# A change to a kernel

A Trainium2 kernel in raw Bass for eight cores. Each change is traced through the code before it is run; then its result is given, and at the end why.

## The inputs

The reference program's inputs, by name, type and shape, before any split over the cores:

~~~text
L0_attn_hidden_states: float32 [4, 512, 512]
L0_attn_Wq: float32 [512, 512]
L0_attn_Wkv: float32 [512, 32]
L0_attn_Wo: float32 [512, 512]
L0_ffn_route_w: float32 [8, 512]
L0_ffn_A: float32 [8, 16, 512]
L0_ffn_Bw: float32 [8, 512, 16]
L1_attn_w_qkv: float32 [1536, 512]
L1_attn_b_qkv: float32 [1536]
L1_attn_w_out: float32 [512, 512]
L1_attn_b_out: float32 [512]
L1_ffn_W_base: float32 [512, 512]
L1_ffn_b_base: float32 [512]
L1_ffn_lora_A: float32 [16, 8, 512]
L1_ffn_lora_B: float32 [16, 512, 8]
L1_ffn_router_W: float32 [16, 512]
L1_ffn_router_b: float32 [16]
L1_ffn_domain_prior: float32 [16]
L1_ffn_active: int32 [4]
~~~

## The kernel

This version passes the check below. Parts that the changes do not touch are left out, as marked.

~~~python
from contextlib import ExitStack
import numpy as np
import concourse.bass as bass
from concourse import mybir
F32 = mybir.dt.float32
F32R = mybir.dt.float32r
BF16 = mybir.dt.bfloat16
I32 = mybir.dt.int32
ALU = mybir.AluOpType
ACT = mybir.ActivationFunctionType
AX = mybir.AxisListType
CORES = 8
P = 128
BATCH, SEQ, D = 4, 512, 512
SHARERS = CORES // BATCH
KC = D // P
QT = SEQ // P
OWN = P // SHARERS
OWN_SEQ = SEQ // SHARERS
OT = OWN_SEQ // P
HEADS, HD = 32, 16
E0, R0 = 8, 16
E1, A1, R1 = 16, 4, 8
Z1 = A1 * R1
EPS = 1e-5
MASKED = -1e30
SCORE_SCALE = HD ** -0.5
RSQRT_MAGIC = 1597463007.0
SIGN_BIT = -2.0 ** 31
UH = 4
UNITS = HEADS // UH
CH = P // HD
CHUNKS = HEADS // CH
STACKS = 3
# ... lines 35 to 37 left out
KV_COLS = V0 + HD
GATED = E0 * R0 + E0
PICKED = Z1 + A1
GROUPS = [(0, 1), (2, 3)]
OWN_GROUPS = [(0,), (1,)]
OTHERS = {"s": "select", "p": "pick", "c": "cut", "k": "project", "n": "rest"}
START_ORDER = "AABsABBAAAcBBpABkB"
MIDDLE_ORDER = "nAABABABBAAABBABABAABABABABBABkB"
LAST_ORDER = "nAABABABABABBAB"
BUSY = {("b_", "T", 0): 6, ("c_", "T", 0): 6, ("c_", "T", 2): 10, ("c_", "z", 0): 8, ("c_", "z", 2): 2,
# ... lines 48 to 50 left out
def merged(steps, groups, order):
    at = {g: iter(steps) for g in "AB"}
    for g in order:
        if g in at:
            yield next(at[g]), groups["AB".index(g)]
        else:
            yield (OTHERS[g], ""), ()
def steps_of(tag, names):
    return [(tag, n) for n in names]
class Attention:
    def __init__(self, tag, own_k, width, groups, half, pieces, views, done_with, first):
        self.first = first
        self.tag, self.own_k, self.width, self.half = tag, own_k, width, half
        self.queries = width * QT
        self.rows = self.queries // P
# ... lines 66 to 76 left out
        self.at = {item: i for i, item in enumerate(order)}
        self.max_at = {item: i for i, item in enumerate(x for x in order if x[0] == "A")}
    def keys(self, g):
        qt = self.groups[g][0]
        return (qt + 1) * P * (QT // self.rows)
# ... lines 82 to 86 left out
ATT1 = Attention(
    "h_", True, OWN,
    [(0, (0, 1)), (0, (2, 3))] + [(1, (j,)) for j in range(UH)], 4,
    [(kt, (0, 1, 2, 3)) for kt in range(QT)],
    (2, 2, 4, 4), (1, 2, 3, 4), 7)
def macaron(nc, w, out):
    ctx = ExitStack()
    def sb(name, shape, dt=F32, c=ctx):
        return c.enter_context(nc.sbuf_tensor(name, shape, dt))
    def ps(name, shape, dt=F32):
        return ctx.enter_context(nc.psum_tensor(name, shape, dt))
    def sem(name):
        return ctx.enter_context(nc.semaphore(name))
    def sems(tag, names):
        return {n: sem(tag + n) for n in names.split()}
    def split(name, shape, c=ctx):
        return sb(name + "_high", shape, F32R, c), sb(name + "_low", shape, F32R, c)
    def dram(name, shape):
        return nc.dram_tensor(name, shape, F32, kind="Internal").ap()
    with ctx:
# ... lines 107 to 133 left out
        def shared(first, then):
            made = []
            sizes = [sum(4 * int(np.prod(s[1:])) for _, s, _ in each) for each in (first, then)]
            with ExitStack() as c:
                made.append([sb(n, s, t, c) for n, s, t in first])
            with ExitStack() as c:
                made.append([sb(n, s, t, c) for n, s, t in then])
            sb(first[0][0] + "_place", [P, max(sizes) // 4])
            return made
        def pair(name, shape):
            return [(name + "_high", shape, F32R), (name + "_low", shape, F32R)]
# ... lines 145 to 147 left out
        (q_parts0,), (q_parts1, k_parts1) = shared([("q_parts0", [P, 4, SEQ], F32R)],
                                                   [("q_parts1", [P, 4, OWN_SEQ], F32R), ("k_parts1", [P, 4, SEQ], F32R)])
        (xhat,), (oT, den) = shared([("xhat", [P, QT, D], F32)], [("oT", [P, 2, SEQ], F32), ("den", [P, 2, SEQ], F32)])
        (xT, wh, whT), probs = shared([("xT", [P, KC, SEQ], F32), ("wh", [P, QT, E0 * R0], F32), ("whT", [P, QT, P], F32)],
                                      [("probs0", [P, UH, SEQ], F32), ("probs1", [P, UH, SEQ - P], F32)])
        (k_all, kv_first, vv0), (vv1,) = shared(
            [("k_all", [P, SEQ], F32R), ("kv_first", [KV_COLS, SEQ], F32R), ("vv0", [P, QT, HD, 2], F32)],
            [("vv1", [P, QT, HEADS, HD, 2], F32)])
        (q0, kv0, o0), kv1 = shared([("w_q0", full, F32), ("w_kv0", [P, KC, KV_COLS], F32), ("w_o0", full, F32)],
                                    pair("w_v1", full) + pair("w_k1", full))
        w_v1, w_k1 = kv1[0:2], kv1[2:4]
        half_w = [P, KC, D // 2]
        first, then = shared(
            pair("w_q0", full) + pair("w_kv0", [P, KC, KV_COLS])
            + [(f"Qs0_{i}", [P, UH, SEQ], F32R) for i in range(STACKS)] + pair("w_o0", full)
            + [("staged", half_w, F32)] + pair("cut", half_w),
            pair("w_base", full) + [("gap", [P, D + P], F32)]
            + [(f"Qs1_{i}", [P, UH, OWN_SEQ], F32R) for i in range(STACKS)]
            + [(f"Ks1_{i}", [P, UH, SEQ], F32R) for i in range(STACKS)] + pair("w_q1", full))
        w_q0, w_kv0, Qs0, w_o0, staged, cut = first[0:2], first[2:4], first[4:7], first[7:9], first[9], first[10:12]
        w_base, Qs1, Ks1, w_q1 = then[0:2], then[3:6], then[6:9], then[9:11]
        w_o1 = w_v1
        act_i, act_f, act_n = sb("act_i", [P, A1], I32), sb("act_f", [P, A1]), sb("act_n", [P, A1])
        row_i, row_f = sb("row_i", [P, 2], I32), sb("row_f", [P, 2])
        rank_i, rank_f = sb("rank_i", [P, R1], I32), sb("rank_f", [P, R1])
        iota_i, part_i, part_f = sb("iota_i", [P, E0], I32), sb("part_i", [P, 1], I32), sb("part_f", [P, 1])
        sel_e, sel_r, sel_er = sb("sel_e", [P, A1]), sb("sel_r", [P, R1]), sb("sel_er", [P, A1, R1])
        sel_e16 = sb("sel_e16", [E1, A1])
        (lora_a, lora_b), (o_raw,) = shared([("lora_a", [P, D], F32), ("lora_b", [P, D], F32)], [("o_raw", [P, 2, SEQ], F32)])
        (rout,), (wzT,) = shared([("rout", [E1, D], F32)], [("wzT", [Z1 + 1, QT, P], F32)])
        rb, prior, lprior = sb("rb", [E1, 1]), sb("prior", [E1, 1]), sb("lprior", [E1, 1])
        bias_bc, ones16 = sb("bias_bc", [E1, P]), sb("ones16", [E1, P])
        Y = [ps(f"Y{t}", [P, 512]) for t in range(QT)]
        pS = [ps(f"S{i}", [P, 2, 512]) for i in range(2)]
        Z = [pS[t // 2][:, t % 2, :] for t in range(QT)]
        turning, pO = Y[0:3], Y[3]
        spread_q = {"m_": dram("spread_q0", (CHUNKS, 2 + 2 * HD, CH, SEQ)),
                    "h_": dram("spread_q1", (CHUNKS, 2 + 2 * HD, CH, OWN_SEQ))}
        spread_k = dram("spread_k", (CHUNKS, 2 * HD, CH, SEQ))
        inv_dram = {"m_": dram("inv0", (CHUNKS, CH, SEQ)), "h_": dram("inv1", (CHUNKS, CH, OWN_SEQ))}
        cut_dram = {n: dram(n + "_cut", (2, P, KC, D)) for n in ("w_q1", "w_o1")}
        got_x = [sem(f"got_x{t}") for t in range(QT)]
        got_raw0 = [sem("got_" + n) for n in ("wkv0", "wq0", "wo0")]
        got_ffn0, got_key_rows, got_pos, got_rows, got_raw1, got_bias = (
            sem(n) for n in ("got_ffn0", "got_key_rows", "got_pos", "got_rows", "got_raw1", "got_bias"))
        iotas, made_masks, zeroed, rounded, keys_in = (
            sem(n) for n in ("iotas", "made_masks", "zeroed", "rounded", "keys_in"))
        high0, low0, masks, s_pick, prior_log, picked, pick_read, pick_low = (
            sem(n) for n in ("high0", "low0", "masks", "s_pick", "prior_log", "picked", "pick_read", "pick_low"))
        got_staged, split1, cut_stored = sem("got_staged"), sem("split1"), sem("cut_stored")
        cut_in = {n: sem(n + "_in") for n in cut_dram}
        zeroed1, keys1_in, ones_in, own_in, stored = (
            sem(n) for n in ("zeroed1", "keys1_in", "ones_in", "own_in", "stored"))
        ln_names = "s_ln xhat xt_ready xt_high "
        F = {"a_": sems("ab_", ln_names + "up_done s_gate wh_done wt_ready wt_done y_ready x_done"),
             "c_": sems("cd_", ln_names + "xt_low z_ready s_gate s_mix lg_done ex_done wz_done wt_ready wt_done y_ready x_done"),
             "p_": sems("pq_", ln_names + "xt_low v_ready v_done")}
        F.update({"b_": F["a_"], "d_": F["c_"], "q_": F["p_"]})
        def nth(tag, t):
            return t + 1 + (QT if tag in ("b_", "d_", "q_") else 0)
        AT = {}
        for at in (ATT0, ATT1):
            s = sems(at.tag, "proj hi_done lo_done ready bank_read s_split max_split rows_out max_in s_ready exp_done pv_done o_done "
                             "gathered inverted inv_out inv_in norm_done s_norm out_done x_done " + ("s_bias" if at.own_k else "kv_in v_in v_ready v_read"))
            s["spread_out"] = [sem(f"{at.tag}spread_out{i}") for i in range(2)]
            s["loaded"] = [sem(f"{at.tag}loaded{i}") for i in range(STACKS)]
            s["packed"] = [sem(f"{at.tag}packed{i}") for i in range(2)]
            AT[at.tag] = s
        HEAD0 = [("Q", 0), ("K", 0)] + [("Q", c) for c in range(1, CHUNKS)]
        HEAD1 = [(kind, c) for c in range(CHUNKS) for kind in "KQ"]
        BANKS0 = [Z[0], Z[3], Z[1], Z[2], Y[3]]
        BANKS1 = [Z[0], Z[2], Z[1], Z[3], Y[3]]
        START = steps_of("a_", FFN0) + steps_of("p_", ("ln", "T"))
        MIDDLE = [("m_", "out")] + steps_of("b_", FFN0) + steps_of("c_", FFN1) + steps_of("q_", ("ln", "T", "V"))
        LAST = [("h_", "out")] + steps_of("d_", FFN1)
        TURNS = len(turning)
        EARLY_KEYS = (0, 2)
        EARLY = 2
        def tile_of(t):
            return slice(t * P, (t + 1) * P)
        def x_of(tag):
            return x_own if tag == "d_" else x
        def head_items(at):
            return HEAD1 if at.own_k else HEAD0
        def head_bank(at, i):
            return (BANKS1 if at.own_k else BANKS0)[i % len(BANKS0)]
        def part(at, kind, c, i):
            return chunk_parts(at, kind, c)[:, i, :]
        def chunk_parts(at, kind, c):
            parts = q_parts0 if not at.own_k else q_parts1 if kind == "Q" else k_parts1
            return parts[:, 2 * (c % 2):2 * (c % 2) + 2, :]
        def scores_view(at, i):
            kt, heads = at.pieces[i]
            buf, each, wide = pS[i % 2], at.views[kt], at.queries - kt * at.width
            if len(heads) == each:
                return buf[:, 0, 0:each * wide].rearrange("p (j w) -> p j w", w=wide)
            if each == 1:
                return buf[:, :, 0:wide]
            return buf[:, :, 0:each * wide].rearrange("p i (j w) -> p i j w", w=wide)
        def probs_of(at, kt, heads):
            view = probs[kt % 2][:, heads[0]:heads[-1] + 1, 0:at.queries - kt * at.width]
            each = at.views[kt]
            return view if each in (1, len(heads)) else view.rearrange("p (i j) w -> p i j w", j=each)
        def item_read(eng, at, item):
            s = AT[at.tag]
            if item[0] == "M":
                eng.wait_ge(s["rows_out"], item[1] + 1)
            else:
                eng.wait_ge(s["bank_read"], at.max_at[item] + 1)
        def stack_loaded(eng, at, n):
            loads = 4 if at.own_k else 2
            eng.wait_ge(AT[at.tag]["loaded"][n % STACKS], (n // STACKS + 1) * loads * 16)
        def store_parts(eng, at, i, kind, c):
            eng.wait_ge(AT[at.tag]["lo_done"], i + 1)
            dst = spread_q[at.tag][c, 2:, :, :] if kind == "Q" else spread_k[c]
            eng.dma_start(dst.rearrange("(i d) h t -> (d h) i t", i=2), chunk_parts(at, kind, c).bitcast(F32)
                          ).then_inc(AT[at.tag]["spread_out"][c % 2], 16)
        def queries(at, n):
            return (Qs1 if at.own_k else Qs0)[n % STACKS]
        def keys(at, n, j, rows, cols):
            return Ks1[n % STACKS][0:rows, j, cols] if at.own_k else k_all[0:rows, cols]
        with nc.Block() as block:
            @block.tensor
            def _(pe):
                def products(dst, factors, start=True, stop=True):
                    for i, (a, b) in enumerate(factors):
                        last = pe.matmul(dst, a, b, start=start and i == 0, stop=stop and i == len(factors) - 1)
                    return last
                def thrice(a, b, chunks=range(KC)):
                    found = []
                    for k in chunks:
                        (ah, al_), (bh, bl) = a(k), b(k)
                        found += [(ah, bh), (ah, bl), (al_, bh)]
                    return found
                def act_cols(cols):
                    return lambda k: (act_high[:, k, cols], act_low[:, k, cols])
                def keep_busy(count):
                    for _ in range(count):
                        pe.matmul(Z[3].rearrange("p (k q) -> p k q", q=P), identb[:],
                                  identb[:].unsqueeze(1).broadcast_to([P, 512 // P, P]), start=True, stop=True)
                def turn_rows(tag, t):
                    s = F[tag]
                    keep_busy(BUSY.get((tag, "T", t), 0))
                    pe.wait_ge(s["xhat"], nth(tag, t))
                    for k in range(KC):
                        last = pe.transpose(Y[t][:, k * P:(k + 1) * P], xhat[:, t, k * P:(k + 1) * P], ident[:])
                    last.then_inc(s["xt_ready"], 1)
                def up(tag, t):
                    s = F[tag]
                    if tag == "a_" and t == 0:
                        pe.wait_ge(got_ffn0, 32)
                    pe.wait_ge(s["xt_high"], nth(tag, t))
                    products(Y[t][:, 0:GATED], [(xT[:, k, tile_of(t)], w_ar0[:, k, :]) for k in range(KC)]
                             ).then_inc(s["up_done"], 1)
                def turn_gated(tag, t):
                    s = F[tag]
                    pe.wait_ge(s["wh_done"], nth(tag, t))
                    pe.transpose(Y[t][:, 0:P], wh[:, t, :], ident[:]).then_inc(s["wt_ready"], 1)
                def down(tag, t):
                    s = F[tag]
                    pe.wait_ge(s["wt_done"], nth(tag, t))
                    pe.matmul(Y[t][:], whT[:, t, :], w_b0[:], start=True, stop=True).then_inc(s["y_ready"], 1)
                def low_rank(tag, t):
                    s = F[tag]
                    keep_busy(BUSY.get((tag, "z", t), 0))
                    if tag == "c_" and t == 0:
                        pe.wait_ge(pick_low, 1)
                        pe.wait_ge(pick_read, 3)
                    pe.wait_ge(s["xt_high"], nth(tag, t))
                    pe.wait_ge(s["xt_low"], nth(tag, t))
                    products(Z[t][:, 0:PICKED], thrice(act_cols(tile_of(t)), lambda k: (w_z1[0][:, k, :], w_z1[1][:, k, :]))
                             ).then_inc(s["z_ready"], 1)
                def base(tag, t):
                    if tag == "c_" and t == 0:
                        pe.wait_ge(split1, SPLIT_AT["w_base"])
                    products(Y[t][:], thrice(act_cols(tile_of(t)), lambda k: (w_base[0][:, k, :], w_base[1][:, k, :])), stop=False)
                def turn_mixed(tag, t):
                    s = F[tag]
                    pe.wait_ge(s["wz_done"], nth(tag, t))
                    pe.transpose(Z[t][0:Z1, 0:P], wz[:, t, :], ident[:]).then_inc(s["wt_ready"], 1)
                def experts(tag, t):
                    s = F[tag]
                    pe.wait_ge(s["wt_done"], nth(tag, t))
                    pe.matmul(Y[t][:], wzT[:, t, :], w_b1[:], start=False, stop=True).then_inc(s["y_ready"], 1)
                def values_of_tile(tag, t):
                    s = F[tag]
                    if t == 0:
                        pe.wait_ge(split1, SPLIT_AT["w_v1"])
                    pe.wait_ge(s["xt_high"], nth(tag, t))
                    pe.wait_ge(s["xt_low"], nth(tag, t))
                    products(Y[t][:], thrice(act_cols(tile_of(t)), lambda k: (w_v1[0][:, k, :], w_v1[1][:, k, :]))
                             ).then_inc(s["v_ready"], 1)
                def output(at, t, chunks):
                    s, weights = AT[at.tag], w_o1 if at.own_k else w_o0
                    pe.wait_ge(s["norm_done"], chunks[-1] + 1 + (t if chunks[-1] == CHUNKS - 1 else 0))
                    if chunks[0] == 0:
                        if t == QT - 1:
                            pe.wait_ge(s["o_done"], UNITS)
                        if t == 0:
                            for item in at.items[-TURNS:]:
                                item_read(pe, at, item)
                            if at.own_k:
                                pe.wait_ge(cut_in["w_o1"], 2 * KC * 16)
                            else:
                                pe.wait_ge(high0, 3)
                                pe.wait_ge(low0, 3)
                    last = products(Y[t][:], thrice(act_cols(tile_of(t)), lambda k: (weights[0][:, k, :], weights[1][:, k, :]), chunks),
                                    start=chunks[0] == 0, stop=chunks[-1] == CHUNKS - 1)
                    if chunks[-1] == CHUNKS - 1:
                        last.then_inc(s["out_done"], 1)
                run = {"T": turn_rows, "up": up, "down": down, "z": low_rank, "base": base, "experts": experts, "V": values_of_tile}
                def step(tag, name, tiles):
                    for t in tiles:
                        if name == "turn":
                            (turn_gated if tag in ("a_", "b_") else turn_mixed)(tag, t)
                        elif name == "out":
                            output(ATT0 if tag == "m_" else ATT1, t, range(CHUNKS - 1, CHUNKS))
                        elif name in run:
                            run[name](tag, t)
                def project(at, i, kind, c, tokens=slice(0, SEQ)):
                    s = AT[at.tag]
                    cols = slice(c * P, (c + 1) * P)
                    if not at.own_k:
                        weights = w_kv0 if kind == "K" else w_q0
                        cols = slice(0, KV_COLS) if kind == "K" else cols
                    else:
                        weights = w_k1 if kind == "K" else w_q1
                    if at.own_k and kind == "Q":
                        moving = lambda k: tuple(a[:, k, :].rearrange("p (t q) -> p t q", q=P)[:, :, 0:OWN] for a in (act_high, act_low))
                        tokens = slice(0, at.queries)
# ... lines 378 to 385 left out
                def max_scores(at, n, lo, hi):
                    s = AT[at.tag]
                    for g in range(lo, hi):
# ... lines 389 to 393 left out
                        qt, heads = at.groups[g]
                        wide, mask = at.keys(g), causal_own if at.own_k else causal
                        masked = SHARERS * P if at.own_k else P
                        view = turning[at.at[item] % 3][:, 0:len(heads) * wide].rearrange("p (h k) -> p h k", k=wide)
                        for i, j in enumerate(heads):
# ... lines 399 to 403 left out
                def max_rows(at, n):
                    s, item = AT[at.tag], ("M", n)
                    pe.wait_ge(s["max_split"], n + 1)
                    item_read(pe, at, at.items[at.at[item] - 3])
                    for qt in range(at.rows):
                        last = pe.transpose(turning[at.at[item] % 3][0:2 * UH, tile_of(qt)],
                                            nm_parts[:, qt].rearrange("p i h -> p (i h)").bitcast(F32), ident[:])
                    last.then_inc(s["ready"], 1)
                def scores(at, n, i):
# ... lines 413 to 418 left out
                    each, wide = at.views[kt], at.queries - kt * at.width
                    together = 1 if at.own_k else each
                    for a in range(0, len(heads), each):
                        bank = pS[i % 2][:, a // each, 0:each * wide].rearrange("p (j w) -> p j w", w=wide)
# ... lines 423 to 430 left out
                def values(at, n, kt):
                    s, NP = AT[at.tag], len(at.pieces)
                    pe.wait_ge(s["exp_done"], n * NP + at.done_with[kt])
                    if kt == 0 and n > 0:
                        pe.wait_ge(s["o_done"], n)
                    for j in range(UH):
                        v = (vv1[:, kt, n * UH + j] if at.own_k else vv0[:, kt]).rearrange("p d s -> p (d s)")
                        last = pe.matmul(pO[32 * j:32 * (j + 1), kt * at.width:at.queries], v,
                                         probs[kt % 2][:, j, 0:at.queries - kt * at.width],
                                         start=kt == 0, stop=kt == QT - 1)
                    last.then_inc(s["pv_done"], 1)
                def gather(at, n):
                    s, r = AT[at.tag], (n % 2) * UH * HD
                    pe.wait_ge(s["o_done"], n + 1)
                    for i, bank in enumerate(Z[0:2]):
                        last = pe.matmul(bank[r:r + UH * HD, 0:at.queries], ident[:, i:P:2], o_raw[:, n % 2, 0:at.queries],
                                         start=True, stop=True)
                    last.then_inc(s["gathered"], 1)
                def units(at):
                    G, NP, s = len(at.groups), len(at.pieces), AT[at.tag]
                    mid = (at.half + G + 1) // 2
                    max_scores(at, 0, TURNS if at.own_k else 0, G)
                    max_rows(at, 0)
                    max_scores(at, 1, 0, at.half)
# ... lines 455 to 498 left out
                def pick_active():
                    pe.wait_ge(s_pick, PICKS)
                    for k in range(KC):
                        pe.matmul(Z[0][:, k * PICKED:k * PICKED + Z1], lora_a[:, k * P:(k + 1) * P],
                                  sel_er[:].rearrange("p a r -> p (a r)"), start=k == 0, stop=True, skip_group_check=True)
                        last = pe.matmul(Z[0][:, k * PICKED + Z1:(k + 1) * PICKED], rout[:, k * P:(k + 1) * P], sel_e16[:],
                                         start=False, stop=True, skip_group_check=True)
                    last.then_inc(picked, 1)
                    pe.matmul(Z[1][0:Z1, :], sel_er[:].rearrange("p a r -> p (a r)"), lora_b[:], start=True, stop=True).then_inc(picked, 1)
                    pe.matmul(Z[2][:, 0:A1], bias_bc[:], sel_e16[:], start=True, stop=True).then_inc(picked, 1)
# ... lines 509 to 545 left out
                for (tag, name), tiles in merged(MIDDLE, GROUPS, MIDDLE_ORDER):
                    step(tag, name, tiles)
                    if tag == "project":
# ... lines 549 to 551 left out
                        for i in EARLY_KEYS:
                            project(ATT1, i, *HEAD1[i], first_half)
                s = AT["h_"]
                pe.wait_ge(split1, SPLIT_AT["w_k1"])
                pe.wait_ge(cut_in["w_q1"], 32)
# ... lines 557 to 569 left out
            def _(act):
                def take_rows(tag, t):
                    s = F[tag]
                    act.wait_ge(s["xt_ready"], nth(tag, t))
                    act.copy((xT if tag in ("a_", "b_") else act_high)[:, :, tile_of(t)],
                             Y[t][:].rearrange("p (k q) -> p k q", k=KC)).then_inc(s["xt_high"], 1)
                def take_turned(tag, t):
                    s = F[tag]
                    act.wait_ge(s["wt_ready"], nth(tag, t))
                    if tag in ("a_", "b_"):
                        act.copy(whT[:, t, :], Y[t][:, 0:P]).then_inc(s["wt_done"], 1)
                    else:
                        act.copy(wzT[0:Z1, t, :], Z[t][0:Z1, 0:P]).then_inc(s["wt_done"], 1)
                def take_values(tag, t):
                    s = F[tag]
                    act.wait_ge(s["v_ready"], t + 1)
                    act.copy(vv1[:, t, :, :, 0], Y[t][:].rearrange("p (h d) -> p h d", h=HEADS)).then_inc(s["v_done"], 1)
                def exp_logits(tag, t):
                    s = F[tag]
                    act.wait_ge(s["lg_done"], nth(tag, t))
                    act.activation(ex[:, t, :], lg[:, t, :], ACT.Exp, bias=nm[:, t:t + 1],
                                   accum_out=sm[:, t:t + 1]).then_inc(s["ex_done"], 1)
                run = {"V": take_values, "T": take_rows, "turn": take_turned, "z": exp_logits}
                def step(tag, name, tiles):
                    for t in tiles:
                        if name in run:
                            run[name](tag, t)
                def high(at, i, kind, c):
                    s = AT[at.tag]
                    act.wait_ge(s["proj"], i + 1)
                    if not at.own_k and kind == "K":
                        act.copy(kv_first[0:3 * HD, :], head_bank(at, i)[0:3 * HD, :]).then_inc(s["hi_done"], 1)
                        act.copy(kv_first[V0:KV_COLS, :].bitcast(F32), head_bank(at, i)[V0:KV_COLS, :]).then_inc(s["v_in"], 1)
                        return
                    if c >= 2:
                        act.wait_ge(s["spread_out"][c % 2], (2 if at.own_k else 1) * 16)
                    src = head_bank(at, i)[:, 0:at.queries if kind == "Q" else SEQ]
                    if at.own_k:
                        col = c + (CHUNKS if kind == "K" else 0)
                        act.activation(part(at, kind, c, 0), src, ACT.Identity, bias=b_qk1[:, col:col + 1]).then_inc(s["hi_done"], 1)
                    else:
                        act.copy(part(at, kind, c, 0), src).then_inc(s["hi_done"], 1)
                def copy_max(at, n):
                    s = AT[at.tag]
                    if n > 0:
                        act.wait_ge(s["max_in"], n * 16)
                    act.wait_ge(s["ready"], at.at[("M", n)] + 1)
                    act.copy(nm_rows[:, 0:at.queries], turning[at.at[("M", n)] % 3][0:2 * UH, 0:at.queries]).then_inc(s["rows_out"], 1)
                def exps(at, n, i):
                    s, NP = AT[at.tag], len(at.pieces)
                    kt, heads = at.pieces[i]
                    if n * QT + kt >= 2:
                        act.wait_ge(s["pv_done"], n * QT + kt - 1)
                    act.wait_ge(s["s_ready"], n * NP + i + 1)
                    act.activation(probs_of(at, kt, heads), scores_view(at, i), ACT.Exp, scale=SCORE_SCALE).then_inc(s["exp_done"], 1)
# ... lines 625 to 666 left out
            def _(dve):
                V_SCALE = (1024.0 / 27.0) ** 2
                LN = 9
                def norm(tag, tiles):
                    s, G = F[tag], len(tiles)
                    base = (nth(tag, tiles[0]) - 1) * LN
                    def each(i, op):
                        for j, t in enumerate(tiles):
                            if i:
                                dve.wait_ge(s["s_ln"], base + (i - 1) * G + j + 1)
                            op(t, ln_ve[:, t:t + 1], ln_y[:, t:t + 1], ln_a[:, t:t + 1]).then_inc(s["s_ln"], 1)
                    def statistics(t, v, y, a):
                        if tag == "a_":
                            dve.wait_ge(got_x[t], 16)
                        elif tag in ("b_", "d_"):
                            dve.wait_ge(AT["m_" if tag == "b_" else "h_"]["x_done"], t + 1)
                        else:
                            before = {"p_": "a_", "c_": "b_", "q_": "c_"}[tag]
                            dve.wait_ge(F[before]["x_done"], nth(before, t))
                        return dve.bn_stats(stats[:, t, :], x_of(tag)[:, t, :])
# ... lines 687 to 700 left out
                def low_rows(tag, tiles):
                    if tag in ("a_", "b_"):
                        return
                    s = F[tag]
                    for t in tiles:
                        dve.wait_ge(s["xt_high"], nth(tag, t))
                        dve.tensor_tensor(act_low[:, :, tile_of(t)], Y[t][:].rearrange("p (k q) -> p k q", k=KC),
                                          act_high[:, :, tile_of(t)].bitcast(F32), ALU.subtract).then_inc(s["xt_low"], 1)
# ... lines 709 to 711 left out
                    def each(i, op):
                        for j, t in enumerate(tiles):
                            if i:
                                dve.wait_ge(s["s_gate"], base + (i - 1) * G + j + 1)
                            else:
                                dve.wait_ge(s["up_done"], nth(tag, t))
                            op(t, Y[t][:, E0 * R0:GATED], mx[:, t:t + 1], pick[:, t:t + 1]).then_inc(s["s_gate" if i < 4 else "wh_done"], 1)
# ... lines 719 to 725 left out
                def add_half(tag, tiles):
                    s = F[tag]
                    for t in tiles:
                        xt = x_of(tag)[:, t, :]
                        dve.wait_ge(s["y_ready"], nth(tag, t))
                        dve.scalar_tensor_tensor(xt, Y[t][:], 0.5, xt, ALU.mult, ALU.add).then_inc(s["x_done"], 1)
                def logits(tag, tiles):
                    s = F[tag]
                    for t in tiles:
                        dve.wait_ge(s["z_ready"], nth(tag, t))
                        dve.tensor_tensor(lg[:, t, :], Z[t][:, Z1:PICKED], gate_b[:], ALU.add).then_inc(s["s_gate"], 1)
                    for t in tiles:
                        dve.wait_ge(s["s_gate"], nth(tag, t))
                        dve.tensor_reduce(nm[:, t:t + 1], lg[:, t, :], AX.X, ALU.max, negate=True).then_inc(s["lg_done"], 1)
# ... lines 740 to 753 left out
                def add_output(tag, tiles):
                    s = AT[tag]
                    for t in tiles:
                        xt = (x_own if tag == "h_" else x)[:, t, :]
                        dve.wait_ge(s["out_done"], t + 1)
                        if tag == "h_":
                            dve.wait_ge(s["s_bias"], t + 1)
                        dve.tensor_tensor(xt, Y[t][:], xt, ALU.add).then_inc(s["x_done"], 1)
# ... lines 762 to 764 left out
                def low(at, i, kind, c):
                    s = AT[at.tag]
                    dve.wait_ge(s["hi_done"], i + 1)
                    if not at.own_k and kind == "K":
                        rows = kv_first[2 * HD:3 * HD, :]
                        dve.tensor_tensor(rows, head_bank(at, i)[2 * HD:3 * HD, :], rows.bitcast(F32), ALU.subtract).then_inc(s["lo_done"], 1)
                        return
                    src, h = head_bank(at, i)[:, 0:at.queries if kind == "Q" else SEQ], part(at, kind, c, 0).bitcast(F32)
                    if at.own_k:
                        col = c + (CHUNKS if kind == "K" else 0)
                        dve.scalar_tensor_tensor(part(at, kind, c, 1), src, b_qk1[:, col:col + 1], h, ALU.add, ALU.subtract
# ... lines 776 to 778 left out
                def maxima(at, n, lo, hi):
                    s = AT[at.tag]
                    for g in range(lo, hi):
                        item = ("A", n, g)
                        dve.wait_ge(s["ready"], at.at[item] + 1)
                        if g == 0 and n > 0:
                            dve.wait_ge(s["max_split"], n)
                        qt, heads = at.groups[g]
                        m, wide = len(heads), at.keys(g)
                        dve.tensor_reduce(neg_max[:, qt, heads[0]:heads[0] + m],
                                          turning[at.at[item] % 3][:, 0:m * wide].rearrange("p (h k) -> p h k", h=m),
                                          AX.X, ALU.max, negate=True).then_inc(s["bank_read"], 1)
                def split_max(at, n):
                    s = AT[at.tag]
                    h, l = nm_parts[:, 0:at.rows, 0, :], nm_parts[:, 0:at.rows, 1, :]
                    item_read(dve, at, ("A", n, len(at.groups) - 1))
                    if n > 0:
                        dve.wait_ge(s["ready"], at.at[("M", n - 1)] + 1)
                    dve.tensor_copy(h, neg_max[:, 0:at.rows, :]).then_inc(s["s_split"], 1)
                    dve.wait_ge(s["s_split"], n + 1)
                    dve.tensor_tensor(l, neg_max[:, 0:at.rows, :], h.bitcast(F32), ALU.subtract).then_inc(s["max_split"], 1)
                def normalise_rest(at):
                    for t in range(at.rows // 2, at.rows):
                        normalise_last(at, t)
                def invert_sums(at, c):
                    s = AT[at.tag]
                    for i in range(2):
                        dve.wait_ge(s["packed"][i], (c + 1) * 32)
                    view = sums[:, c % 2, 0:at.queries // HD]
                    dve.reciprocal(view, view).then_inc(s["inverted"], 1)
                def normalise(at, c, src, cols, inverses, k):
# ... lines 810 to 812 left out
                    dve.wait_ge(s["s_norm"], k + 1)
                    if at.own_k:
                        dve.tensor_scalar(h, o, b_v1[:, c:c + 1], None, ALU.add).then_inc(s["s_norm"], 1)
                        dve.wait_ge(s["s_norm"], k + 2)
# ... lines 817 to 821 left out
                def normalise_chunk(at, c):
                    dve.wait_ge(AT[at.tag]["inv_in"], (c + 1) * 16)
                    cols = slice(0, at.queries)
                    normalise(at, c, oT[:, c % 2, cols], cols, 0, 2 * c)
                def normalise_last(at, t):
                    s, c, k, cols = AT[at.tag], CHUNKS - 1, 2 * (CHUNKS - 1) + 3 * t, tile_of(t)
                    dve.wait_ge(s["gathered"], 2)
                    dve.reciprocal(den[:, 1, cols], Z[1][:, cols]).then_inc(s["s_norm"], 1)
                    dve.wait_ge(s["s_norm"], k + 1)
                    normalise(at, c, Z[0][:, cols], cols, 1, k + 1)
                def units(at):
# ... lines 833 to 838 left out
                    for n in range(UNITS):
# ... lines 840 to 844 left out
                        if n % 2 == 1 and n >= 3:
                            normalise_chunk(at, (n - 3) // 2)
                        if at.own_k and 2 <= n < 2 + OT:
                            if n == 2:
                                dve.wait_ge(own_in, QT * 16)
# ... lines 850 to 857 left out
                    def one(ins):
                        nonlocal k
                        ins.then_inc(s_pick, 1)
                        k += 1
                        dve.wait_ge(s_pick, k)
# ... lines 863 to 870 left out
                    one(dve.tensor_scalar(row_i[:, 1:2], part_i[:], R1 - 1, None, ALU.bitwise_and))
                    one(dve.tensor_copy(row_f[:], row_i[:]))
                    one(dve.tensor_copy(part_f[:], part_i[:]))
                    one(dve.tensor_copy(rank_f[:], rank_i[:]))
                    one(dve.tensor_scalar(sel_e[:], act_f[:], row_f[:, 0:1], None, ALU.is_equal))
                    one(dve.tensor_scalar(sel_r[:], rank_f[:], row_f[:, 1:2], None, ALU.is_equal))
                    one(dve.tensor_tensor(sel_er[:], sel_e[:].unsqueeze(2).broadcast_to([P, A1, R1]),
                                          sel_r[:].unsqueeze(1).broadcast_to([P, A1, R1]), ALU.mult))
                    one(dve.tensor_scalar(sel_e16[:], act_f[0:E1, :], part_f[0:E1, :], None, ALU.is_equal))
                    dve.wait_ge(prior_log, 1)
                    one(dve.tensor_tensor(rb[:], rb[:], lprior[:], ALU.add))
                    one(dve.tensor_scalar(bias_bc[:], ones16[:], rb[:, 0:1], None, ALU.mult))
                    assert k == PICKS
                def low_picked():
                    dve.wait_ge(pick_read, 1)
                    dve.tensor_tensor(w_z1[1][:].rearrange("p k m -> p (k m)"), Z[0][:, 0:KC * PICKED],
                                      w_z1[0][:].rearrange("p k m -> p (k m)").bitcast(F32), ALU.subtract).then_inc(pick_low, 1)
                dve.wait_ge(iotas, 3)
                dve.tensor_scalar(number8[:], iota_i[:], float(-E0), None, ALU.add).then_inc(masks, 1)
                dve.wait_ge(masks, 1)
                for (tag, name), tiles in merged(START, GROUPS, START_ORDER):
                    run.get(name, nothing)(tag, tiles)
                    if tag == "select":
                        picks()
                    if tag == "pick":
                        low_picked()
                dve.wait_ge(got_pos, 2 * 16)
                dve.tensor_scalar(causal[:], pos_row[:, 0:P], pos_col[:, 0:1], MASKED, ALU.is_gt, ALU.mult).then_inc(masks, 1)
                dve.tensor_scalar(causal_t[:], pos_row[:, 0:P], pos_col[:, 0:1], MASKED, ALU.is_lt, ALU.mult).then_inc(masks, 1)
                dve.tensor_scalar(causal_own[:], pos_row[:], pos_col[:, 1:2], MASKED, ALU.is_gt, ALU.mult).then_inc(masks, 1)
                s = AT["m_"]
                for i in range(ATT0.first):
                    if i == 2:
                        dve.wait_ge(s["v_ready"], 1)
                        dve.tensor_copy(vv0[:, :, :, 0], Z[3][:, 0:QT * HD].rearrange("p (t d) -> p t d", t=QT)).then_inc(s["v_read"], 1)
                    low(ATT0, i, *HEAD0[i])
                units(ATT0)
                for (tag, name), tiles in merged(MIDDLE, GROUPS, MIDDLE_ORDER):
                    if tag == "rest":
                        normalise_rest(ATT0)
                    run.get(name, nothing)(tag, tiles)
                for i in range(ATT1.first):
                    low(ATT1, i, *HEAD1[i])
                units(ATT1)
                for (tag, name), tiles in merged(LAST, OWN_GROUPS, LAST_ORDER):
                    if tag == "rest":
                        normalise_rest(ATT1)
                    run.get(name, nothing)(tag, tiles)
            @block.gpsimd
            def _(pool):
                places = {"w_v1": w_v1, "w_k1": w_k1, "w_base": w_base}
                def half_cols(i):
                    return slice(HALVES[i][1] * (D // 2), (HALVES[i][1] + 1) * (D // 2))
                def load_half(i):
                    pool.dma_start(staged[:], w[HALVES[i][0]].rearrange("(c p) m -> p c m", p=P)[:, :, half_cols(i)]).then_inc(got_staged, 16)
                def split_half(i):
                    name, cols = HALVES[i][0], half_cols(i)
                    cuts = sum(n not in places for n, _ in HALVES[:i])
                    if name in places:
                        h, l = (p[:, :, cols] for p in places[name])
                    else:
                        h, l = cut[0][:], cut[1][:]
                        if cuts:
                            pool.wait_ge(cut_stored, cuts * 32)
                    if name == "w_base":
                        pool.wait_ge(AT["m_"]["proj"], len(HEAD0))
                    pool.wait_ge(got_staged, (i + 1) * 16)
                    pool.tensor_copy(h, staged[:]).then_inc(split1, 1)
                    pool.wait_ge(split1, 2 * i + 1)
                    pool.tensor_tensor(l, staged[:], h.bitcast(F32), ALU.subtract).then_inc(split1, 1)
                    pool.wait_ge(split1, 2 * i + 2)
                    if i + 1 < len(HALVES):
                        load_half(i + 1)
                    if name not in places:
                        for p in range(2):
                            pool.dma_start(cut_dram[name][p, :, :, cols], cut[p][:].bitcast(F32)).then_inc(cut_stored, 16)
                pool.memset(ident[:], 0.0).then_inc(zeroed, 1)
                pool.memset(identb[:], 0.0).then_inc(zeroed, 1)
                pool.iota(part_i[:], [[0, 1]], base=0, channel_multiplier=1).then_inc(iotas, 1)
                pool.iota(rank_i[:], [[1, R1]], base=0, channel_multiplier=0).then_inc(iotas, 1)
                pool.iota(iota_i[:], [[1, E0]], base=0, channel_multiplier=0).then_inc(iotas, 1)
                pool.wait_ge(zeroed, 2)
                for m in (ident, identb):
                    pool.affine_select(out=m[:], in_=m[:], compare_op=ALU.not_equal, fill=1.0, base=0,
                                       pattern=[[-1, P]], channel_multiplier=1).then_inc(made_masks, 1)
                pool.memset(ones16[:], 1.0).then_inc(made_masks, 1)
                for m in [k_all] + list(Qs0):
                    pool.memset(m[:].bitcast(F32), 0.0).then_inc(zeroed, 1)
                pool.memset(vv0[:, :, :, 1], 1.0).then_inc(ones_in, 1)
                load_half(0)
                pool.wait_ge(got_key_rows, 16)
                pool.tensor_copy(key_rows_r[:], key_rows[:]).then_inc(rounded, 1)
                split_half(0)
                for i, (m, (h, l)) in enumerate(((kv0, w_kv0), (q0, w_q0))):
                    pool.wait_ge(high0, i + 1)
                    pool.tensor_tensor(l[:], m[:], h[:].bitcast(F32), ALU.subtract).then_inc(low0, 1)
                pool.wait_ge(got_raw0[2], 16)
                pool.tensor_copy(w_o0[0][:], o0[:]).then_inc(high0, 1)
                pool.wait_ge(high0, 3)
                pool.tensor_tensor(w_o0[1][:], o0[:], w_o0[0][:].bitcast(F32), ALU.subtract).then_inc(low0, 1)
                pool.wait_ge(low0, 3)
                for i in range(1, len(HALVES)):
                    split_half(i)
                pool.wait_ge(AT["m_"]["out_done"], QT)
                for m in Ks1 + Qs1:
                    pool.memset(m[:].bitcast(F32), 0.0).then_inc(zeroed1, 1)
                for t in range(QT):
                    pool.memset(vv1[:, t, :, :, 1], 1.0).then_inc(ones_in, 1)
                for i, (kind, c) in enumerate(HEAD1):
                    if kind == "K" and c >= 2:
                        pool.wait_ge(AT["h_"]["loaded"][c - 1], 4 * 16)
                    store_parts(pool, ATT1, i, kind, c)
            @block.sync
            def _(sp):
                def chunks(name):
                    return w[name].rearrange("(c p) m -> p c m", p=P)
                def load_stack(at, n):
                    s, c, h = AT[at.tag], n // 2, (n % 2) * UH
                    sp.wait_ge(s["spread_out"][c % 2], (2 if at.own_k else 1) * (c // 2 + 1) * 16)
                    if n >= STACKS:
                        sp.wait_ge(s["s_ready"], (n - STACKS + 1) * len(at.pieces))
                    def load(stack, src, row, lo, hi):
                        sp.dma_start(stack[n % STACKS][row:row + hi - lo, :, :].bitcast(F32),
                                     src[c, lo:hi, h:h + UH, :]).then_inc(s["loaded"][n % STACKS], 16)
                    Q = Qs1 if at.own_k else Qs0
                    load(Q, spread_q[at.tag], 0, 0, 2 + 2 * HD)
                    load(Q, spread_q[at.tag], 2 + 2 * HD, 2, 2 + HD)
                    if at.own_k:
                        load(Ks1, spread_k, PART0, 0, HD)
                        load(Ks1, spread_k, PART0 + HD, 0, 2 * HD)
                def load_max(at, n):
                    s = AT[at.tag]
                    sp.wait_ge(s["rows_out"], n + 1)
                    sp.dma_start(queries(at, n)[MAX0:P, :, :].bitcast(F32), nm_rows[:, 0:at.queries].bitcast(F32)
                                 ).then_inc(s["max_in"], 16)
                def pack(at, n):
                    s, c, r = AT[at.tag], n // 2, (n % 2) * UH * HD
                    rows = slice(r, r + UH * HD)
                    if n % 2 == 0 and c >= 2:
                        sp.wait_ge(s["norm_done"], c - 1)
                        sp.wait_ge(s["inv_out"], (c - 1) * 16)
                    sp.wait_ge(s["o_done"], n + 1)
                    sp.dma_start(sums[rows, c % 2, 0:at.queries // HD], o_raw[1:P:2 * HD, n % 2, 0:at.queries]
                                 ).then_inc(s["packed"][n % 2], 16)
                    sp.dma_start(oT[rows, c % 2, 0:at.queries], o_raw[0:P:2, n % 2, 0:at.queries]).then_inc(s["packed"][n % 2], 16)
                def store_inverses(at, c):
                    s = AT[at.tag]
                    sp.wait_ge(s["inverted"], c + 1)
                    sp.dma_start(inv_dram[at.tag][c].rearrange("h (d q) -> (h d) q", d=HD), sums[:, c % 2, 0:at.queries // HD]
                                 ).then_inc(s["inv_out"], 16)
                def load_inverses(at, c):
                    s = AT[at.tag]
                    sp.wait_ge(s["inv_out"], (c + 1) * 16)
                    if c:
                        sp.wait_ge(s["norm_done"], c)
                    sp.dma_start(den[:, 0, 0:at.queries], inv_dram[at.tag][c].unsqueeze(1).broadcast_to([CH, HD, at.queries])
                                 ).then_inc(s["inv_in"], 16)
                def units(at):
                    load_max(at, 0)
                    for n in range(UNITS):
                        if n + 1 < UNITS:
                            load_max(at, n + 1)
                        if at.own_k and 1 <= n <= KC:
                            if n == 1:
                                sp.wait_ge(F["q_"]["v_done"], QT)
                            for p in range(2):
                                sp.dma_start(w_o1[p][:, n - 1, :].bitcast(F32), cut_dram["w_o1"][p, :, n - 1, :]
                                             ).then_inc(cut_in["w_o1"], 16)
                        if n % 2 == 0 and n >= 2:
                            store_inverses(at, n // 2 - 1)
                        if n + STACKS < UNITS:
                            load_stack(at, n + STACKS)
                        if n % 2 == 0 and n >= 2:
                            load_inverses(at, n // 2 - 1)
                        if n // 2 < CHUNKS - 1:
                            pack(at, n)
                for t in range(QT):
                    sp.dma_start(x[:, t, :], w["x"][t * P:(t + 1) * P, :]).then_inc(got_x[t], 16)
                sp.dma_start(w_ar0[:], chunks("ar0")).then_inc(got_ffn0, 16)
                sp.dma_start(w_b0[:], w["b0"]).then_inc(got_ffn0, 16)
                sp.dma_start(act_i[:], w["active"].partition_broadcast(P)).then_inc(got_raw1, 16)
                sp.dma_start(lora_a[:], w["lora_a"]).then_inc(got_raw1, 16)
                sp.dma_start(lora_b[:], w["lora_b"]).then_inc(got_raw1, 16)
                sp.dma_start(rout[:], w["router_w"]).then_inc(got_raw1, 16)
                sp.dma_start(rb[:], w["router_b"].rearrange("(e a) -> e a", a=1)).then_inc(got_raw1, 16)
                sp.dma_start(prior[:], w["prior"].rearrange("(e a) -> e a", a=1)).then_inc(got_raw1, 16)
                sp.dma_start(w_b1[Z1:Z1 + 1, :], w["b_base"].rearrange("(a d) -> a d", a=1)).then_inc(got_raw1, 16)
                sp.dma_start(kv0[:], chunks("wkv0")).then_inc(got_raw0[0], 16)
                sp.dma_start(q0[:], chunks("wq0")).then_inc(got_raw0[1], 16)
                sp.dma_start(key_rows[:], w["key_rows"]).then_inc(got_key_rows, 16)
                for tag in spread_q:
                    sp.dma_start(spread_q[tag][:, 0:2, :, :], w["slopes"][:, :, :, 0:spread_q[tag].shape[3]]
                                 ).then_inc(got_rows, 16)
                sp.dma_start(pos_row[:], w["pos_row"].partition_broadcast(P)).then_inc(got_pos, 16)
                sp.dma_start(pos_col[:], w["pos_col"]).then_inc(got_pos, 16)
                sp.dma_start(o0[:], chunks("wo0")).then_inc(got_raw0[2], 16)
                sp.dma_start(b_qk1[:], w["bqk1"]).then_inc(got_bias, 16)
                sp.dma_start(b_v1[:], w["bv1"]).then_inc(got_bias, 16)
                sp.dma_start(b_o1[:], w["bo1"].partition_broadcast(P)).then_inc(got_bias, 16)
                sp.wait_ge(rounded, 1)
                sp.wait_ge(zeroed, 3 + STACKS)
                for row, at in ((0, 0), (2, MAX0)):
                    sp.dma_start(k_all[at:at + 2, :].bitcast(F32), key_rows_r[row:row + 2, :].bitcast(F32)).then_inc(keys_in, 16)
                s = AT["m_"]
                sp.wait_ge(got_rows, 2 * 16)
                for i, (kind, c) in enumerate(HEAD0):
                    if kind == "K":
                        sp.wait_ge(s["lo_done"], i + 1)
                        sp.dma_start(k_all[PART0:PART0 + 3 * HD, :].bitcast(F32), kv_first[0:3 * HD, :].bitcast(F32)).then_inc(s["kv_in"], 16)
                        load_stack(ATT0, 0)
                        load_stack(ATT0, 1)
                    else:
                        store_parts(sp, ATT0, i, kind, c)
                        if c == 1:
                            load_stack(ATT0, 2)
                units(ATT0)
                sp.wait_ge(s["out_done"], QT)
                sp.wait_ge(cut_stored, len(cut_dram) * 2 * 32)
                sp.wait_ge(split1, 2 * len(HALVES))
                for p in range(2):
                    sp.dma_start(w_q1[p][:].bitcast(F32), cut_dram["w_q1"][p]).then_inc(cut_in["w_q1"], 16)
                sp.wait_ge(zeroed1, 2 * STACKS)
                for m in Ks1:
                    for row, at in ((0, 0), (2, MAX0)):
                        for j in range(UH):
                            sp.dma_start(m[at:at + 2, j, :].bitcast(F32), key_rows_r[row:row + 2, :].bitcast(F32)).then_inc(keys1_in, 16)
                for t in range(QT):
                    sp.wait_ge(F["c_"]["x_done"], t + 1)
                    sp.dma_start(x_own[(t % SHARERS) * OWN:(t % SHARERS + 1) * OWN, t // SHARERS, :], x[0:OWN, t, :]).then_inc(own_in, 16)
                for n in range(STACKS):
                    load_stack(ATT1, n)
                units(ATT1)
                for t in range(OT):
                    sp.wait_ge(F["d_"]["x_done"], nth("d_", t))
                    sp.dma_start(out[t], x_own[:, t, :]).then_inc(stored, 16)
                sp.wait_ge(stored, OT * 16)
HALVES = [("w_q1", 0), ("w_v1", 0), ("w_q1", 1), ("w_v1", 1), ("w_o1", 0), ("w_k1", 0), ("w_o1", 1), ("w_k1", 1),
          ("w_base", 0), ("w_base", 1)]
SPLIT_AT = {name: 2 * (HALVES.index((name, 1)) + 1) for name, _ in HALVES}
PICKS = 16
def kernel(**inputs):
# ... lines 1112 to 1114 left out
    def by_dim(m):
        return m.reshape(*m.shape[:-1], CHUNKS, CH, HD).swapaxes(-1, -2).reshape(m.shape)
# ... lines 1117 to 1160 left out
    aps = {n: nc.dram_tensor(f"in_{n}", a.shape, mybir.dt.from_np(a.dtype), kind="ExternalInput").ap()
           for n, a in arrays[0].items()}
    out = nc.dram_tensor("out_x", (OT, P, D), F32, kind="ExternalOutput").ap()
# ... lines 1164 to 1168 left out
~~~

## The check

Each version is built for the chip and then run in the instruction-level simulator with its race detector on. The run must end, and the outputs must be finite and agree with the reference within bounds. A version can fail by a data race, a semaphore race, a deadlock, NaN or inf, wrong values, a read of memory that it has not written, or a refusal by the build. The simulator fills memory that was never written with NaN and refuses most reads of bytes that still belong to an earlier tile.

## Change 1, to the kernel above

~~~diff
--- before.py
+++ after.py
@@ -255,7 +255,7 @@
             else:
                 eng.wait_ge(s["bank_read"], at.max_at[item] + 1)
         def stack_loaded(eng, at, n):
-            loads = 4 if at.own_k else 2
+            loads = 5 if at.own_k else 3
             eng.wait_ge(AT[at.tag]["loaded"][n % STACKS], (n // STACKS + 1) * loads * 16)
         def store_parts(eng, at, i, kind, c):
             eng.wait_ge(AT[at.tag]["lo_done"], i + 1)
@@ -993,7 +993,8 @@
                         sp.dma_start(stack[n % STACKS][row:row + hi - lo, :, :].bitcast(F32),
                                      src[c, lo:hi, h:h + UH, :]).then_inc(s["loaded"][n % STACKS], 16)
                     Q = Qs1 if at.own_k else Qs0
-                    load(Q, spread_q[at.tag], 0, 0, 2 + 2 * HD)
+                    load(Q, spread_q[at.tag], 2, 2, 2 + 2 * HD)
+                    load(Q, spread_q[at.tag], 0, 0, 2)
                     load(Q, spread_q[at.tag], 2 + 2 * HD, 2, 2 + HD)
                     if at.own_k:
                         load(Ks1, spread_k, PART0, 0, HD)
~~~

### Trace

1. The diff in order.
 - `stack_loaded`: `loads` goes from 4 to 5 for ATT1 and from 2 to 3 for ATT0. It touches the waits on `loaded[0..2]`.
 - `load_stack`: the Q load of rows 0 to 33 becomes two DMAs, rows 2 to 33 and rows 0 to 1. Each adds 16 to `loaded[n % STACKS]`. The buffers are `Qs0`/`Qs1` and the source is `spread_q`.

2. Are the same bytes delivered? `load(stack, src, row, lo, hi)` writes rows `row:row + hi - lo` from `src[c, lo:hi, h:h + UH, :]`. With `2, 2, 2 + 2 * HD` it is rows 2 to 33 from source 2 to 33. With `0, 0, 2` it is rows 0 to 1 from source 0 to 1. Together these equal the former 34 rows. The third load stays at rows 34 to 49. The destinations are disjoint, so the DMAs need no order among themselves.

3. Who writes the source rows? Rows 0 to 1 of `spread_q` come from `w["slopes"]`, and sp waits `got_rows` for 32, both DMAs, before any `load_stack`. Rows 2 to 33 come from `store_parts`; `load_stack` waits `spread_out[c % 2]` first. That holds for both new loads, since the wait stands before `def load`. The zeroing is covered too: sp passed `zeroed` 3 + STACKS, or `zeroed1` 2 * STACKS, which counts all six memsets.

4. Do the counts in `stack_loaded` match? ATT0, n = 0: three Q loads, 48, wait 1 * 3 * 16 = 48. n = 4: slot 1, wait 96, two trips of 48. n = 7: slot 1, third trip, 144. ATT1, n = 0: three Q loads and two K loads, 80, wait 80. n = 5: slot 2, 160. n = 7: slot 1, 240. All match, so PE reads only after every load of the stack.

5. Is a reused slot protected? For n >= 3 sp waits `s_ready` for (n - 2) * pieces, so unit n - 3 has finished its scores before either new DMA is issued. `load_max` writes rows from `MAX0` on, apart from rows 0 to 49 as in the old loads; the split adds no row.

6. Does anything else wait on `loaded`? The Pool block has, for K with c >= 2, `pool.wait_ge(AT["h_"]["loaded"][c - 1], 4 * 16)`. The literal 4 is not changed. HEAD1 is K0, Q0, K1, Q1, K2, Q2, K3, Q3. At K2 Pool waits `loaded[1]` for 64; at K3 it waits `loaded[2]` for 64. Previously stack 1 gave exactly 4 * 16 = 64, so only completion of all four DMAs met it. Now stack 1 has five DMAs on `loaded[1]`, to 80, and 64 lies inside the batch.

7. Which increments meet 64? The five DMAs are issued by sp back to back with no wait between them. The Trainium skill's page on DMA states that completion is not FIFO per issuing engine, and that an intermediate value does not tell which bytes have landed. So any four of the five can give 64, or partial increments of all five, and the fifth increment is unordered with Pool's wait. The same happens at K3 on `loaded[2]`.

8. Does that wait guard data as well? It precedes Pool's store of K2 into `spread_k[2]`, while stack 1 reads `spread_k[0]` and `spread_q[0]`: disjoint DRAM. It also keeps the K2 increment of `spread_out[0]` behind sp's `spread_out[0]` >= 32 waits for stacks 0 and 1; any increment of stack 1 shows that sp has passed these. So values stay right and no bytes clash; only the semaphore itself is ambiguous.

9. Is a partial wait used elsewhere? `got_x` has one semaphore per tile, `packed` is split by parity, `got_ffn0` is waited for at 32 of 32, `own_in` at 64 of 64, and `max_in` steps are chained through `rows_out`. Each printed case takes a full batch or an ordered one, so the new 64 of 80 stands alone.

10. Deadlock? 64 is below 80, so Pool always gets through; K2 and Q2 stores then feed stack 4. No cycle appears. The DMA operands are plain two-row copies of fp32 on SP, legal as before. The middle lines of `scores` and `project` are left out and are not relied on.

11. Weighing: data, counts and reuse hold. The fault met is Pool's wait for 64 on a semaphore that five unordered DMAs raise to 80, present on every schedule. The race detector should report it as a semaphore race once ATT1's K2 is stored; the remaining chance is that it accepts a wait inside a batch.

Verdict before the run: it fails with a semaphore race (chance of passing: 14 in 100).

### Result

The version failed with a semaphore race.

~~~text
SemaphoreRace: Pool (I-4031) waits for semaphore $226 h_loaded1 >= 64, which can be met by SP (I-4213) (incremented it to 16), SP (I-4214) (incremented it to 32), SP (I-4215) (incremented it to 48), SP (I-4216) (incremented it to 64) and also by SP (I-4214) (incremented it to 32), SP (I-4215) (incremented it to 48), SP (I-4216) (incremented it to 64), SP (I-4217) (incremented it to 80): on hardware the wait may pass after either.
~~~

## Trying a fix

Steps 6 and 7 found this fault. `h_loaded1` is `loaded[1]` of ATT1; SP I-4213 to I-4217 are the five loads of stack 1, and Pool I-4031 waits for 64 of their 80. The literal `4 * 16` must follow `loads = 5`; the same line serves K3 on `loaded[2]`.

~~~diff
--- before.py
+++ after.py
@@ -979,5 +979,5 @@
                 for i, (kind, c) in enumerate(HEAD1):
                     if kind == "K" and c >= 2:
-                        pool.wait_ge(AT["h_"]["loaded"][c - 1], 4 * 16)
+                        pool.wait_ge(AT["h_"]["loaded"][c - 1], 5 * 16)
                     store_parts(pool, ATT1, i, kind, c)
             @block.sync
~~~

At 80 only all five loads of stack 1, or of stack 2 for K3, meet the wait. Stack 4 needs `spread_out[0]` at 64, which the stores after the K2 wait supply. Stack 5 waits for the scores of unit 2, which themselves waited for the full 80 of `loaded[2]`, so its increments follow the counted ones. Stacks 1 and 2 need only chunks 0 and 1, stored before, so no cycle forms. The left-out lines carry the small remaining risk. Chance of passing: 95 in 100.

The patched version passed the check.

The run confirms that the new total clears the check; the patched version was not run on a chip. The patch cures the fault: only all five loads reach 80. It keeps the split whole, and Pool now waits for the fifth load, as it waited for every load before. K3 on `loaded[2]` shares the line. That the scores of unit 2 wait for `loaded[2]` is likely, since the lines with that wait are left out.

## Why change 1 failed

The deciding rule, given by the message and by the Trainium skill's page on DMA, is that DMAs in flight complete in no fixed order, so a count inside a batch names no particular DMA. Before the change the batch was four DMAs, so 64 was its full total.

On a chip the early pass is real, but by the printed code the K2 store writes `spread_k[2]`, while stack 1 reads chunk 0 of `spread_q` and `spread_k`. Any increment of stack 1 also shows that SP has passed its `spread_out` waits for stacks 0 and 1. Damage is therefore unlikely (not run).

The trace in hindsight. The forecast was right. Step 6 decided it by finding the literal 4 in Pool's wait, and step 7 gave the rule; both hold. Recounted, the totals of step 4 agree with `stack_loaded`. One slip bears on nothing: step 10 calls the DMA operands two-row copies, but of the two new loads one carries 32 rows (2 to 33) and only the other carries two. The result settles the doubt left in step 11, whether the detector accepts a wait inside a batch: it does not. Step 7 names the same short count on `loaded[2]` at K3; the message reports only `h_loaded1`, and the one line changed in the patched version corrects both. Step 8's claim that values stay right rests on printed lines and was not run by itself. Step 6 did not rely on the left-out lines, and the pass of the patched version shows no second fault behind the first.

To carry over. When a change alters how many DMAs raise a semaphore, look for every wait on that semaphore on every engine, literal counts included, and check that each still asks for a full batch, or that every increment it leaves out is ordered after the wait or after the increments it counts.
